# A change to a kernel

A Trainium2 kernel in raw Bass. Each change is traced through the code before it is run; then its result is given, and at the end why.

## The inputs

From the reference program:

~~~python
kernel_name = 'mk_xattn_ffn_d2_seqx_r4_0da4d4'
~~~

The reference program's inputs, by name, type and shape:

~~~text
x: float32 [16, 112, 256]
ctx_1024: float32 [16, 375, 256]
L0_xattn_Wqkv: float32 [256, 768]
L0_xattn_bqkv: float32 [768]
L0_xattn_Wqkv_aux: float32 [256, 768]
L0_xattn_bqkv_aux: float32 [768]
L0_xattn_Wo: float32 [256, 256]
L0_xattn_bo: float32 [256]
L0_xattn_g: float32 [16]
L0_ffn_W1: float32 [8, 256, 512]
L0_ffn_b1: float32 [8, 512]
L0_ffn_W2: float32 [8, 512, 256]
L0_ffn_b2: float32 [8, 256]
L0_ffn_Wr: float32 [256, 8]
L0_ffn_br: float32 [8]
L1_xattn_Wk: float32 [256, 256]
L1_xattn_Wv: float32 [256, 256]
L1_xattn_bv: float32 [256]
L1_xattn_Wq: float32 [256, 256]
L1_xattn_bq: float32 [256]
L1_xattn_Wo: float32 [256, 256]
L1_xattn_bo: float32 [256]
L1_ffn_Wg: float32 [256, 16]
L1_ffn_w1: float32 [16, 256, 1024]
L1_ffn_w2: float32 [16, 1024, 256]
~~~

## The kernel

This version passes the check below. Parts that the changes do not touch are left out, as marked.

~~~python
import math
from contextlib import ExitStack
import concourse.bass as bass
from concourse import mybir
F32 = mybir.dt.float32
BF16 = mybir.dt.bfloat16
I32 = mybir.dt.int32
ALU = mybir.AluOpType
ACT = mybir.ActivationFunctionType
AX = mybir.AxisListType.X
B, T, D = 16, 112, 256
S = 375
H, DH = 16, 16
KC, NC = 125, 3
CHUNKS = ((0, 128), (128, 128), (256, S - 256))
KV = S + T
# ... lines 17 to 19 left out
NT = len(TERMS_Q)
QK = NT * DH
ROWS = QK + 6
HG = 4
P = 128
E0, F0 = 8, 512
# ... lines 26 to 33 left out
K_WORDS = H * KV // 2
STACK = K_WORDS + H * T // 2
# ... lines 36 to 69 left out
    def real(self):
        return self.looped() or 0 <= self.c < self.n
# ... lines 72 to 88 left out
def program(nc, a, out):
    with ExitStack() as ctx:
# ... lines 91 to 94 left out
        def sem(name):
            handle = nc.alloc_semaphore(name=name)
            if g.phase_sems is not None:
                g.phase_sems.append(handle)
            return handle
# ... lines 100 to 102 left out
        def keep_busy(to, times):
            for _ in range(times):
                nc.tensor.matmul(to[:, 0:P], g.ident[:, :], g.ident[:, :], start=True, stop=True)
        g.sb, g.sem, g.dram, g.keep_busy = sb, sem, dram, keep_busy
        g.psum = ctx.enter_context(nc.psum_tensor("psum", [P, 8, 512], F32))
        g.bank = [g.psum[:, k, :] for k in range(8)]
        g.xs = sb("xs", [T, B, D])
# ... lines 110 to 123 left out
        g.s_w0 = sem("experts0_loaded")
        g.s_w2 = sem("experts0_down_loaded")
        g.s_qk = sem("qk_loaded")
        g.s_vo = sem("vo_loaded")
        g.s_biases = sem("biases_loaded")
        g.s_b1 = sem("b1_loaded")
        g.s_b2 = sem("b2_loaded")
        g.s_zero = sem("sorted_cleared")
# ... lines 132 to 134 left out
        g.s_made = [sem(f"made_loaded{p}") for p in range(2)]
        g.s_rows = [sem(f"rows_loaded{p}") for p in range(2)]
# ... lines 137 to 139 left out
        g.s_ring1 = [sem(f"w1_loaded{k}") for k in range(4)]
        g.s_ring2 = [sem(f"w2_loaded{k}") for k in range(4)]
# ... lines 142 to 155 left out
def ffn0_views(g):
# ... lines 157 to 168 left out
    g.b2 = part(E0 * D, "p (e d) -> p e d", e=E0)
def attention0(nc, a, g_):
    sem, dram, psum, bank, xs, ident, ident16 = g_.sem, g_.dram, g_.psum, g_.bank, g_.xs, g_.ident, g_.ident16
    neg_half, eps = g_.neg_half, g_.eps
    with ExitStack() as phase:
# ... lines 174 to 191 left out
        g_wide = early([P, H])
        inv_gate = early([P, 2, H])
        gate = early([P, 2, H])
# ... lines 195 to 202 left out
        k_parts = [early([P, 3, 2, KV], BF16) for p in range(2)]
        q_parts = [sb(f"q_parts{p}", [P, 3, 2, T], BF16) for p in range(2)]
        k_rest = early([P, 2, KV])
        q_rest = sb("q_rest", [P, 2, T])
        k_stack = [g_.stacks[0:ROWS, p, 0:K_WORDS].bitcast(BF16).rearrange("r (h n) -> r h n", h=H) for p in range(3)]
        q_stack = [g_.stacks[0:ROWS, p, K_WORDS:STACK].bitcast(BF16).rearrange("r (h n) -> r h n", h=H) for p in range(3)]
        k_flat = [k_stack[p].rearrange("r h n -> r (h n)") for p in range(3)]
        q_flat = [q_stack[p].rearrange("r h t -> r (h t)") for p in range(3)]
        v = [early([P, NC + 1, H, 2 * DH]) for p in range(2)]
        neg_max = sb("neg_max", [T, 2, H])
        max_rest = sb("max_rest", [T, 2, H])
        max_parts = sb("max_parts", [T, 2, 3, H], BF16)
        mt = sb("mt", [QK, T], BF16)
        probs = [sb(f"probs{k}", [P, 4, T]) for k in range(PROBS - 2)] + [early([P, 4, T]) for k in range(2)]
        pv = [sb(f"pv{u}", [P, 2, 2, T]) for u in range(2)]
        inv_sum = [sb(f"inv_sum{u}", [T, H]) for u in range(2)]
# ... lines 219 to 221 left out
        sides = normed[0:ROWS, :, :, :].rearrange("t g s d -> t (g s d)").bitcast(BF16)[:, 0:KV]
        bv = [probs[o][0:T, :, :].rearrange("t j q -> t (j q)")[:, 0:D] for o in range(2)]
        bv_mix, bv_t = mixed_rows[:, :, :].rearrange("t u d -> t (u d)"), mixed
        g_.b1_rows = early([E0 * (F0 // P), P])
        r = router0(nc, g_, phase, bank[4], lambda n: bank[3 if n.c >= LATE else 5][0:T, 0:E0])
        bias_rows = r.rows[0][0:3, 0:D]
        bias_turned = r.rows[1][0:3, 0:D].rearrange("r (a n) -> r a n", a=2)
        nexts_i = sb("nexts_i", [1, E0], I32)
        def slot(k, n):
            return w_p[0:1, k // 6, k // 2 % 3, k % 2, 0:n]
        sizes = dict(tile_no=TILES, edges=ROW_TILES, regions=E0, one_row=E0, taken=E0, tiles_of=E0, tiles_to=E0,
                     owner=TILES, start=TILES, local=TILES, inside=TILES, offset=TILES)
        table = {name: slot(k, n) for k, (name, n) in enumerate(sizes.items())}
        passed = k_rest[0:1, 0, 0:TILES * E0].rearrange("t (j e) -> t j e", e=E0)
        ends = k_rest[0:1, 1, 0:TILES * E0].rearrange("t (j e) -> t j e", e=E0)
        over = k_rest[0:1, 0, 2 * P:2 * P + E0 * ROW_TILES].rearrange("t (e r) -> t e r", e=E0)
        PAD = P + 2 * T
        def pad(engine, experts):
            engine.wait_ge(s["nexts_ready"], 1)
            empty = g_.empty[0:PAD // 4, :].rearrange("p (o n) -> p o n", o=1).broadcast_to((PAD // 4, 4, ROW0))
            for e in experts:
# ... lines 243 to 249 stand in the diff
            high_done rest_done mid_done low_done scored max_done msplit mt_mm mt_ready
            logits_mm exp_done pv_done pv_out turned_mm inverted scaled mixed_made mixed_mm mixed_ready wo_mm x1_ready
            dve_turns pool_turns sp_turns
            table_made totals nexts_ready padded table_step b1_mm b1_made""".split()}
        s_spill = [sem(f"ct_spilled{p}") for p in range(2)]
        s_ctx = [sem(f"ctx_loaded{p}") for p in range(2)]
        s_stack = [sem(f"stack_ready{p}") for p in range(3)]
        s_mr = [sem(f"max_ready{p}") for p in range(2)]
        block = phase.enter_context(nc.Block(no_gpsimd_drain=True))
        def home(b):
            return 4 if b.c == 1 else 0
        def side(n):
            return 4 if n.c == 0 else 0
        def copy_queries(engine, b, part):
            for t in range(NT):
                if TERMS_Q[t] == part:
                    engine.dma_start(q_stack[b.third][t:QK:NT, :, :], q_parts[b.parity][:, part, :, :]).then_inc(s_stack[b.third], 16)
        @block.sync
        def _(sp):
            def load_context(n):
                rows = a["ctx_1024"][n.at()]
                whole = rows[:, 0:2 * P, :].rearrange("o (c k) d -> k (o c) d", k=P)
                sp.dma_start(ctx_in[n.parity][:, 0:2, :], whole).then_inc(s_ctx[n.parity], 16)
                sp.dma_start(ctx_in[n.parity][0:CHUNKS[2][1], 2, :], rows[:, 2 * P:S, :].rearrange("o k d -> k (o d)")).then_inc(s_ctx[n.parity], 16)
            sp.dma_start(xs[:, 0, :], a["x"][0]).then_inc(s["x0_loaded"], 16)
            load_context(Item(0, 0, B))
            sp.dma_start(bias_rows[0:2, :], a["L0_xattn_bqkv"][0:2 * D].rearrange("(r n) -> r n", r=2)).then_inc(s["bias_loaded"], 16)
            sp.dma_start(bias_rows[2:3, :], a["L0_xattn_bqkv_aux"][D:2 * D].rearrange("(r n) -> r n", r=1)).then_inc(s["bias_loaded"], 16)
            sp.dma_start(xs[:, 1, :], a["x"][1]).then_inc(s["x1_loaded"], 16)
            def load_rows(first, end, done):
                sp.dma_start(xs[:, first:end, :], a["x"][first:end].rearrange("b t d -> t b d")).then_inc(s[done], 16)
            def load_expert(e):
                to_1 = g_.w1[:, e.at(), :, :].rearrange("p o k f -> p (o k) f")
                sp.dma_start(to_1, a["L0_ffn_W1"][e.at()].rearrange("o (k p) f -> p (o k) f", p=P)).then_inc(g_.s_w0, 16)
            def copy_keys(b, part):
# ... lines 285 to 297 stand in the diff
                sp.dma_start(g_.ct_dram[b.at()].rearrange("o p a n -> p (o a) n"), ct[b.parity][:, :, :]).then_inc(s_spill[b.parity], 16)
            def step(b):
                if (b + 1).real() and b.c != 1:
                    if b.c >= 1:
                        sp.wait_ge(s["ct_mm"], b.count())
                        sp.sem_inc(s["sp_turns"], 1)
                    load_context(b + 1)
                if b.c == 0:
                    sp.dma_start(xs[:, 2, :], a["x"][2]).then_inc(s["x2_loaded"], 16)
                    load_sides()
                    sp.wait_ge(s["ct_mm"], 1)
                    sp.sem_inc(s["sp_turns"], 1)
                    load_context(b + 2)
                    spill(b)
                if b.c == 3:
                    load_rows(FEW, B, "x5_loaded")
                if b.real():
                    if (b - 3).real():
                        sp.wait_ge(s["logits_mm"], (b - 3).count(16, 16))
                    sp.wait_ge(s["high_done"], b.count(6, 5))
                    copy_queries(sp, b, 0)
                    sp.wait_ge(s["high_done"], b.count(6, 6))
                    copy_keys(b, 0)
                    sp.wait_ge(s["low_done"], b.count(2, 1))
                    copy_queries(sp, b, 1)
                    copy_queries(sp, b, 2)
                    sp.wait_ge(s["mid_done"], b.count(2, 2))
                    copy_keys(b, 1)
                    sp.wait_ge(s["low_done"], b.count(2, 2))
# ... lines 327 to 332 stand in the diff
                    load_expert(b - FIRST)
                if b.c == FIRST + E0:
                    sp.wait_ge(r.own["emptied"], 2)
                    sp.dma_start(g_.sorted0[E0 * REGION:E0 * REGION + P, :], g_.empty[:, :]).then_inc(g_.s_zero, 16)
            def load_down(first, end):
                for e in range(first, end):
                    sp.dma_start(g_.w2[:, e, :, :], a["L0_ffn_W2"][e].rearrange("(k p) d -> p k d", p=P)).then_inc(g_.s_w2, 16)
            def load_later(b):
                if b.c == B + 1:
                    sp.wait_ge(s["logits_mm"], 16 * (B - 2))
                    sp.wait_ge(s_mr[(B - 2) % 2], 16 * (1 + (B - 2) // 2))
                    load_down(0, E0 // 2)
                if b.c == 4:
                    for b_, n in ((g_.bq, "L1_xattn_bq"), (g_.bv, "L1_xattn_bv")):
                        for k in range(2):
                            sp.dma_start(b_[:, k:k + 1], a[n][k * P:(k + 1) * P].rearrange("(p o) -> p o", o=1)).then_inc(g_.s_biases, 16)
                    sp.dma_start(g_.row[:, :], a["L1_xattn_bo"].rearrange("(o n) -> o n", o=1).broadcast_to((T, D))).then_inc(g_.s_biases, 16)
                    sp.dma_start(g_.wg[:, :, :], a["L1_ffn_Wg"].rearrange("(k p) e -> p k e", p=P)).then_inc(g_.s_biases, 16)
                    sp.dma_start(g_.b1_rows, a["L0_ffn_b1"].rearrange("e (f p) -> (e f) p", p=P)).then_inc(g_.s_b1, 16)
                if b.c == B + 2:
                    pad(sp, range(0, 5))
                if b.c == B + 3:
                    sp.wait_ge(s["logits_mm"], 16 * B)
# ... lines 356 to 362 stand in the diff
            unrolled_steps(sp, whole_step)
            for p in range(2):
                sp.wait_ge(s_spill[p], 16 * B // 2)
            sp.wait_ge(g_.s_w0, 16 * E0)
            sp.wait_ge(g_.s_zero, 16)
        @block.gpsimd
        def _(pool):
            def ln(b):
                pool.wait_ge(s["ln_mv_ready"], b.count(1, 1))
                nc.gpsimd.tensor_tensor(ln_rstd[:, 0:1], ln_mv[:, 1:2], eps[0:T, :], ALU.add).then_inc(s["ln_eps_ready"], 1)
                pool.wait_ge(s["ln_eps_ready"], b.count(1, 1))
                nc.gpsimd.tensor_tensor(ln_rstd[:, 1:2], ln_rstd[:, 0:1], neg_half[0:T, :], ALU.pow).then_inc(s["ln_rstd_ready"], 1)
            pool.memset(neg_half[:, :], -0.5).then_inc(s["consts"], 1)
            pool.memset(eps[:, :], EPS).then_inc(s["consts"], 1)
            pool.memset(ident[:, :], 0.0).then_inc(s["consts"], 1)
            pool.memset(ident16[:, :], 0.0).then_inc(s["consts"], 1)
            pool.wait_ge(s["consts"], 4)
            for m in (ident, ident16):
                pool.affine_select(out=m[:, :], in_=m[:, :], compare_op=ALU.not_equal, fill=1.0, base=0,
                                   pattern=[[-1, P]], channel_multiplier=1).then_inc(s["consts"], 1)
            ln(Item(0, 0, B))
            pool.wait_ge(s["ln_rstd_ready"], 1)
            own, other = sides[QK:ROWS, S:KV], sides[QK:ROWS, 0:S]
            pool.memset(sides[QK:ROWS, :], 0.0).then_inc(s["sides_made"], 1)
            pool.wait_ge(s["sides_made"], 1)
            pool.affine_select(out=other, in_=other, compare_op=ALU.is_ge, fill=1.0, base=-3,
                               pattern=[[0, S]], channel_multiplier=1).then_inc(s["sides_made"], 1)
            pool.affine_select(out=own, in_=own, compare_op=ALU.is_ge, fill=1.0, base=2,
                               pattern=[[0, T]], channel_multiplier=-1).then_inc(s["sides_made"], 1)
            pool.wait_ge(s["sides_made"], 3)
            r.constants(pool)
            r.empty_rows(pool, g_.empty)
            def add_c(b):
                pool.wait_ge(s["xn_ready"], b.count(1, 1))
                row = xs[:, b.at(), :].rearrange("t o d -> t (o d)")
                nc.gpsimd.tensor_tensor(row, row, c_wide[:, :], ALU.add).then_inc(s["xc_ready"], 1)
            def step(b):
# ... lines 400 to 403 left out
                if (b - 2).real():
                    if not b.looped() and b.c == 2:
                        pool.wait_ge(s["c_ready"], 1)
# ... lines 407 to 430 left out
        def _(act):
            of_x, of_aux = (a[name].rearrange("(a p) n -> p a n", p=P) for name in ("L0_xattn_Wqkv", "L0_xattn_Wqkv_aux"))
            act.dma_start(w_aux[:, :, 0:D], of_aux[:, :, D:2 * D]).then_inc(s["wk_loaded"], 16)
            act.dma_start(w_x[:, :, 0:2 * D], of_x[:, :, 0:2 * D]).then_inc(s["w_loaded"], 16)
            act.wait_ge(s["consts"], 4)
            nc.scalar.copy(mt[:, 0:1], eps[0:QK, :])
            act.dma_start(w_aux[:, :, D:2 * D], of_aux[:, :, 2 * D:3 * D]).then_inc(s["wv_loaded"], 16)
            act.dma_start(w_x[:, :, 2 * D:3 * D], of_x[:, :, 2 * D:3 * D]).then_inc(s["wv_loaded"], 16)
            g_row = a["L0_xattn_g"].rearrange("(o h) -> o h", o=1)
            act.dma_start(g_wide[:, :], g_row.broadcast_to((P, H))).then_inc(s["out_loaded"], 16)
            for o, name in enumerate(("L0_xattn_bqkv", "L0_xattn_bqkv_aux")):
                row = a[name][2 * D:3 * D].rearrange("(o n) -> o n", o=1)
                act.dma_start(bv[o], row.broadcast_to((T, D))).then_inc(s["out_loaded"], 16)
            bo = a["L0_xattn_bo"].rearrange("(o n) -> o n", o=1)
            act.dma_start(wo[:, :, :], a["L0_xattn_Wo"].rearrange("(a p) n -> p a n", p=P)).then_inc(s["o_loaded"], 16)
            act.dma_start(c_wide[:, :], bo.broadcast_to((T, D))).then_inc(s["o_loaded"], 16)
# ... lines 447 to 451 left out
            def maxima_out(n):
# ... lines 453 to 455 left out
                nc.scalar.copy(mt[:, :], bank[side(n) + 3][0:QK, 256:256 + T // 2].bitcast(BF16)).then_inc(s["mt_ready"], 1)
                act.wait_ge(s["mt_ready"], n.count(1, 1))
                act.dma_start(q_stack[n.third][QK:ROWS, :, :], mt[:, :]).then_inc(s_mr[n.parity], 16)
# ... lines 459 to 461 left out
            def step(b):
# ... lines 463 to 497 left out
                if (b - 1).real():
                    n = b - 1
                    act.wait_ge(s["v01_mm"], n.count(1, 1))
                    nc.scalar.copy(v[n.parity][:, 0:2, :, 0:DH],
                                   bank[home(b)][:, :].rearrange("p (c h d) -> p c h d", c=2, h=H)).then_inc(s["v_ready"], 1)
                if (b - 4).real() and (b - 2).real():
                    r.copy_in(act, b - 4)
                if (b - 1).real():
                    act.wait_ge(s["v23_mm"], n.count(1, 1))
                    last_rows = CHUNKS[2][1]
                    nc.scalar.copy(v[n.parity][0:last_rows, 2, :, 0:DH],
                                   bank[home(b) + 1][0:last_rows, 0:D].rearrange("p (h d) -> p h d", h=H)).then_inc(s["v_ready"], 1)
                    nc.scalar.copy(v[n.parity][0:T, 3, :, 0:DH],
                                   bank[home(b) + 1][0:T, D:2 * D].rearrange("p (h d) -> p h d", h=H)).then_inc(s["v_ready"], 1)
# ... lines 512 to 514 left out
                if b.real():
                    if (b - 2).real():
                        act.wait_ge(s_stack[(b - 2).third], (b - 2).turn(192, 192, 3))
                    if not b.looped() and b.c == 0:
                        act.wait_ge(s["bias_ready"], 1)
# ... lines 520 to 522 left out
                    for h in range(2):
                        for o, high in enumerate((k_parts[b.parity][:, 0, h, S:KV], q_parts[b.parity][:, 0, h, :])):
# ... lines 525 to 532 left out
        def _(dve):
            def ln(b):
                if b.c in (0, 1, 2, 3, FEW):
                    dve.wait_ge(s[f"x{b.c}_loaded"], 16)
                row = xs[:, b.at(), :].rearrange("t o d -> t (o d)")
# ... lines 538 to 547 left out
            def heads_inside():
                for o, raw in ((2, w_aux[:, :, 0:D]), (0, w_x[:, :, 0:D]), (1, w_x[:, :, D:2 * D])):
                    if o == 2:
                        dve.wait_ge(s["wk_loaded"], 16)
                    if o == 0:
                        dve.wait_ge(s["bias_loaded"], 32)
                        nc.vector.tensor_copy(bias_turned[:, :, :].rearrange("r a (d h) -> r a d h", d=DH),
                                              bias_rows[:, :].rearrange("r (h a d) -> r a d h", a=2, d=DH)).then_inc(s["bias_made"], 1)
                        dve.wait_ge(s["w_loaded"], 16)
                    for c in range(2):
                        nc.vector.tensor_copy(w_p[:, c, o, :, :].rearrange("p a (d h) -> p a d h", d=DH),
                                              raw[:, c, :].rearrange("p (h a d) -> p a d h", a=2, d=DH)).then_inc(s["w_made"], 1)
                dve.wait_ge(s["bias_mm"], 1)
                nc.vector.tensor_copy(bias_t[:, :, :], bank[7][:, 0:6].rearrange("p (a o) -> p a o", a=2)).then_inc(s["bias_ready"], 1)
            heads_inside()
            def limit():
                dve.wait_ge(s["out_loaded"], 16 * 3)
                nc.vector.tensor_scalar(g_wide[:, :], g_wide[:, :], -80.0, 80.0, ALU.max, ALU.min).then_inc(s["g_limit"], 1)
            def gates():
                dve.wait_ge(s["g_exp"], 2)
                nc.vector.tensor_scalar(inv_gate[:, :, :], inv_gate[:, :, :], 1.0, None, ALU.add).then_inc(s["inv_gate_ready"], 1)
                dve.wait_ge(s["inv_gate_ready"], 1)
                nc.vector.reciprocal(gate[:, :, :], inv_gate[:, :, :]).then_inc(s["gate_step"], 1)
                dve.wait_ge(s["gate_step"], 1)
                for o in range(2):
                    row = bv[o].rearrange("t (h d) -> t h d", h=H)
                    wide = gate[0:T, o, :].rearrange("t (h o) -> t h o", o=1).broadcast_to((T, H, DH))
                    nc.vector.tensor_tensor(row, row, wide, ALU.mult).then_inc(s["gate_step"], 1)
                dve.wait_ge(s["gate_step"], 3)
                nc.vector.tensor_tensor(bv_mix[:, :], bv[0], bv[1], ALU.add).then_inc(s["bv_mix"], 1)
                for p in range(2):
                    for c in range(NC + 1):
# ... lines 580 to 585 stand in the diff
                dve.sem_inc(s["dve_turns"], 1)
                turned = bank[6 + u][0:T, :].rearrange("t (k d) -> t k d", k=H)
                nc.vector.reciprocal(inv_sum[u][:, :].rearrange("t (k o) -> t k o", o=1), turned[:, :, DH:DH + 1]).then_inc(s["inverted"], 1)
                dve.wait_ge(s["inverted"], n.count(2, u + 1))
                nc.vector.tensor_tensor(normed[:, :, :, :].rearrange("t g s (j d) -> t (g s j) d", d=DH), turned[:, :, 0:DH],
                                        inv_sum[u][:, :].rearrange("t (k o) -> t k o", o=1).broadcast_to((T, H, DH)), ALU.mult).then_inc(s["scaled"], 1)
                dve.wait_ge(s["scaled"], n.count(2, u + 1))
                nc.vector.tensor_tensor(mixed_rows[:, u, :].rearrange("t (g d) -> t g d", g=2), normed[:, :, 0, :], normed[:, :, 1, :],
                                        ALU.add).then_inc(s["mixed_made"], 1)
            def lay_out():
                step, vec = s["table_step"], nc.vector
                def wide(name, rows, to):
                    pattern = "t (o e) -> t o e" if rows else "t (j o) -> t j o"
                    return table[name].rearrange(pattern, o=1).broadcast_to(to)
                dve.wait_ge(s["totals"], 2)
                vec.tensor_copy(table["taken"], bank[7][0:1, 0:E0]).then_inc(step, 1)
                dve.wait_ge(step, 1)
                vec.tensor_tensor(over, wide("taken", False, (1, E0, ROW_TILES)), wide("edges", True, (1, E0, ROW_TILES)),
# ... lines 604 to 609 left out
                vec.tensor_tensor(passed, wide("tiles_to", True, (1, TILES, E0)), wide("tile_no", False, (1, TILES, E0)),
# ... lines 611 to 613 left out
                vec.tensor_tensor(ends, passed, wide("tiles_to", True, (1, TILES, E0)), ALU.mult).then_inc(step, 1)
# ... lines 615 to 632 left out
            def rest_qk(b):
                for h in range(2):
                    for o, (rest, high) in enumerate(((k_rest[:, h, S:KV], k_parts[b.parity][:, 0, h, S:KV]), (q_rest[:, h, :], q_parts[b.parity][:, 0, h, :]))):
# ... lines 636 to 638 left out
            def constant():
                dve.wait_ge(s["o_loaded"], 32)
                dve.wait_ge(s["c_mm"], 1)
                nc.vector.tensor_tensor(c_wide[:, :], bank[3][0:T, 0:D], c_wide[:, :], ALU.add).then_inc(s["c_ready"], 1)
            def step(b):
                for k in range(8):
                    if (b - 2).real():
# ... lines 646 to 653 left out
                        nc.vector.tensor_reduce(neg_max[:, 1, h:h + 2], psum[0:T, pair:pair + 2, S:KV], AX, ALU.max, negate=True).then_inc(s["max_done"], 1)
                    if (b - 4).real() and not (b - 2).real():
                        if k == 1 and b.c != B + 3:
                            r.stats(dve, b - 4, xs, s["x1_ready"])
                        if k == 5:
                            r.norm(dve, b - 4, xs)
                if (b - 2).real():
                    n = b - 2
                    dve.wait_ge(s["max_done"], n.count(8, 8))
                    if (n - 1).real():
                        dve.wait_ge(s["mt_mm"], n.count())
                    nc.vector.tensor_copy(max_parts[:, :, 0, :], neg_max[:, :, :]).then_inc(s["msplit"], 1)
                    dve.wait_ge(s["msplit"], n.count(4, 1))
                    nc.vector.tensor_tensor(max_rest[:, :, :], neg_max[:, :, :], max_parts[:, :, 0, :], ALU.subtract).then_inc(s["msplit"], 1)
                    dve.wait_ge(s["msplit"], n.count(4, 2))
                    nc.vector.tensor_copy(max_parts[:, :, 1, :], max_rest[:, :, :]).then_inc(s["msplit"], 1)
                    dve.wait_ge(s["msplit"], n.count(4, 3))
                    nc.vector.tensor_tensor(max_parts[:, :, 2, :], max_rest[:, :, :], max_parts[:, :, 1, :], ALU.subtract).then_inc(s["msplit"], 1)
                if (b - 4).real() and (b - 2).real():
# ... lines 673 to 680 stand in the diff
                if b.c == 1:
                    gates()
                if (b - 4).real():
                    r.choose(dve, b - 4, r.bias[:, :])
                if b.real():
                    if (b - 1).real():
                        dve.wait_ge(s["low_done"], b.count(2))
                    dve.wait_ge(s["high_done"], b.count(6, 1))
                    rest_k(b, 1)
                if (b - 4).real() and b.c != B + 2:
                    r.place_rows(dve, b - 4)
                    r.place_done(b - 4)
                if b.real():
                    dve.wait_ge(s["high_done"], b.count(6, 5))
                    rest_qk(b)
                    dve.wait_ge(s["high_done"], b.count(6, 6))
                    rest_k(b, 0)
# ... lines 698 to 707 left out
                if (b - 3).real():
# ... lines 709 to 711 left out
                    row = xs[:, n.at(), :].rearrange("t o d -> t (o d)")
                    nc.vector.tensor_tensor(row, bank[1][0:T, 0:D], row, ALU.add).then_inc(s["x1_ready"], 1)
                if b.c == B + 2:
                    r.stats(dve, b - 3, xs, s["x1_ready"])
# ... lines 716 to 727 left out
        def _(pe):
            pe.wait_ge(s["consts"], 6)
            g_.keep_busy(bank[6], 10)
            def turn_bias():
                pe.wait_ge(s["bias_made"], 1)
                for h in range(2):
                    last = nc.tensor.transpose(bank[7][:, 3 * h:3 * h + 3], bias_turned[:, h, :], ident[0:3, 0:3])
                last.then_inc(s["bias_mm"], 1)
# ... lines 736 to 740 left out
            def constant_row():
                pe.wait_ge(s["bv_t"], 1)
                pe.wait_ge(s["o_loaded"], 32)
# ... lines 744 to 756 left out
            def max_scores(n, k):
# ... lines 758 to 769 left out
                for j in range(2):
                    h = 2 * k + j
                    rows = min(P, (H - h) * T)
                    last = nc.tensor.matmul(bank[side(n) + 2 - 2 * (k % 2) + j][0:rows, 0:KV], q_flat[n.third][0:QK, h * T:h * T + rows],
                                            k_stack[n.third][0:QK, h, :], start=True, stop=True)
                last.then_inc(s["scored"], 1)
            def logits(n, k):
# ... lines 777 to 785 left out
                for j in range(4):
                    h = 4 * g + j
                    first = h * KV + lo
                    wide = min(P, H * KV - first)
                    last = nc.tensor.matmul(bank[4 + k % 2][0:wide, j * T:(j + 1) * T], k_flat[n.third][:, first:first + wide],
# ... lines 791 to 800 left out
                    col = (2 * (g % 2) + o) * T
                    last = nc.tensor.matmul(bank[6 + g // 2][32 * j:32 * j + 32, col:col + T], v[n.parity][0:keys, chunk, h, :],
                                            probs[k % PROBS][0:keys, j, :], start=(c <= 1), stop=(c == 0 or c == 3))
                last.then_inc(s["pv_done"], 1)
            def total(n):
                pe.wait_ge(r.s["placing"], n.count(3, 1))
                to = bank[7 if n.c == B - 1 else 2]
                nc.tensor.matmul(to[0:1, 0:E0], r.ones[:, 0:1], g_.acc[1 - n.parity][:, :], start=True, stop=True).then_inc(s["totals"], 1)
            def turn_context(b, h):
                for c, (lo, keys) in enumerate(CHUNKS):
                    last = nc.tensor.transpose(bank[home(b) + 1 + h][:, lo:lo + keys], ctx_in[b.parity][0:keys, c, h * P:(h + 1) * P],
                                               ident[0:keys, 0:keys])
                return last
            def keys_of(b, h):
                for a_ in range(2):
                    last = nc.tensor.matmul(bank[home(b) + (0, 3)[h]][:, 0:S], w_p[:, a_, 2, h, :], ct[b.parity][:, a_, :],
                                            start=(a_ == 0), stop=(a_ == 1))
# ... lines 818 to 825 stand in the diff
            def slots(b):
                n, ahead = b - 3, b - 2
                def keys(first, end):
                    if n.real():
                        for k in range(first, end):
                            logits(n, k)
                def maxima(first, end):
                    if ahead.real():
                        for k in range(first, end):
                            max_scores(ahead, k)
                def sums(first, end):
                    if n.real():
                        for k in range(first, end):
                            values(n, k)
                if n.c == B - 2:
                    first_logits(n)
                if n.c == 0:
# ... lines 843 to 885 left out
            def turn_maxima(n):
                pe.wait_ge(s["msplit"], n.count(4, 4))
                pe.wait_ge(s["max_done"], n.count(8, 8))
                nc.tensor.transpose(bank[side(n) + 3][0:QK, 256:256 + T // 2].bitcast(BF16), max_parts[:, :, :, :].rearrange("t s k h -> t (s k h)"),
                                    ident16[0:T, 0:T]).then_inc(s["mt_mm"], 1)
            def third_step(b):
# ... lines 892 to 902 left out
                values_of(v_n, 0)
                values_of(v_n, 1)
                max_scores(n, 2)
                pe.wait_ge(s["ct_ready"], b.count(2, 1))
                values_of(v_n, 2)
                max_scores(n, 3)
                values_of(v_n, 3)
                max_scores(n, 4)
                constant_row()
                max_scores(n, 5)
                pe.wait_ge(s["c_ready"], 1)
                keys_of(b, 1)
                max_scores(n, 6)
                pe.wait_ge(s["ct_ready"], b.count(2, 2))
                queries_of(b, 0)
                max_scores(n, 7)
                queries_of(b, 1)
# ... lines 920 to 925 stand in the diff
                    return
                slots(b)
                if b.real():
                    if (b - 2).real():
                        pe.wait_ge(s["max_done"], (b - 2).count(8, 7))
                    pe.wait_ge(s_ctx[b.parity], b.turn(32, 32))
                    turn_context(b, 1)
                if (b - 4).real() and not (b - 2).real():
                    r.turn(pe, b - 4, ident)
                if b.real():
                    pe.wait_ge(s["xn_ready"], b.count(1, 1))
                    if (b - 2).real():
                        pe.wait_ge(s["max_done"], (b - 2).count(8, 8))
                    turn_rows(b)
                    turn_context(b, 0).then_inc(s["ct_mm"], 1)
                    if b.c == 0:
                        turn_bias()
                if (b - 2).real():
                    turn_maxima(b - 2)
                if (b - 3).real():
                    turn(b - 3, 0)
                    turn(b - 3, 1)
# ... lines 948 to 954 stand in the diff
                        pe.wait_ge(s["wv_loaded"], 32)
                    if b.real():
                        pe.wait_ge(s["xt_ready"], b.count(1, 1))
                        pe.wait_ge(s["ct_ready"], b.count(2, 1))
                    else:
                        pe.wait_ge(s["max_done"], (b - 2).count(8, 8))
                    values_of(n, 0)
                    values_of(n, 1)
                    values_of(n, 2)
                    if (b - 4).real():
                        r.turn(pe, b - 4, ident)
                    values_of(n, 3)
                elif (b - 2).real():
                    r.turn(pe, b - 4, ident)
                if (b - 4).real():
                    r.score(pe, b - 4)
                if (b - 3).real():
                    turn_back(b - 3, 0)
                    if b.c > B:
                        g_.keep_busy(bank[2], 2)
# ... lines 975 to 977 left out
                    if b.c > B + 1:
                        g_.keep_busy(bank[2], 2)
                if b.real():
# ... lines 981 to 984 left out
                    if b.c == 0:
                        pe.wait_ge(s["w_made"], 2)
                    keys_of(b, 1)
                    if b.c == 0:
                        pe.wait_ge(s["w_made"], 6)
# ... lines 990 to 1007 left out
                if (b - 4).real() and not b.real():
                    if b.c == B + 3:
                        g_.keep_busy(bank[6], 4)
# ... lines 1011 to 1013 left out
                    if b.c == B:
                        g_.keep_busy(bank[2], 4)
                    if b.c == B + 1:
                        total(b - 4)
                    if b.c == B + 2:
                        pe.wait_ge(g_.s_b1, 16)
                        nc.tensor.transpose(bank[0][:, 0:E0 * (F0 // P)], g_.b1_rows[:, :], ident[0:E0 * (F0 // P), 0:E0 * (F0 // P)]).then_inc(s["b1_mm"], 1)
                        g_.keep_busy(bank[4], 8)
                    if b.c == B + 3:
                        total(b - 4)
                        g_.keep_busy(bank[4], 24)
            unrolled_steps(pe, step)
def batch_routing(nc, g, phase, experts, region, tag, scores, scored, counts, acc, expd=None, deep=2):
# ... lines 1027 to 1031 left out
    r.before = sb("before", [T, T], BF16)
# ... lines 1033 to 1045 left out
    s = {n: g.sem(f"{tag}_{n}") for n in "made steps chosen started counted placed placing over pool_turns".split()}
    scattered = [g.sem(f"{tag}_scattered{p}") for p in range(deep)]
# ... lines 1048 to 1128 left out
def router0(nc, g, phase, turn_bank, counts):
    def sb(name, shape, dt=F32):
        return g.sb(f"r0_{name}", shape, dt, phase)
    s = {n: g.sem(f"r0_{n}") for n in "loaded emptied stats mv eps rstd normed turned xt scored dve_turns".split()}
# ... lines 1133 to 1147 left out
    def stats(dve, n, xs, x_ready):
        dve.wait_ge(x_ready, n.count(1, 1))
        dve.sem_inc(s["dve_turns"], 1)
        nc.vector.bn_stats(r.stat[:, :], xs[:, n.at(), :].rearrange("t o d -> t (o d)")).then_inc(s["stats"], 1)
# ... lines 1152 to 1159 left out
    def norm(dve, n, xs):
        dve.wait_ge(s["rstd"], n.count(1, 1))
        if (n - 2).real():
            dve.wait_ge(r.scattered[n.parity], (n - 2).turn(16, 16))
            dve.wait_ge(s["turned"], (n - 2).count(1, 1))
        nc.vector.tensor_scalar(r.rows[n.parity][:, 0:D], xs[:, n.at(), :].rearrange("t o d -> t (o d)"), r.mv[:, 0:1], r.deviation[:, 1:2],
                                ALU.subtract, ALU.mult).then_inc(s["normed"], 1)
        nc.vector.tensor_copy(r.rows[n.parity][:, width - 1:width], r.number[:, n.at()])
# ... lines 1168 to 1184 left out
    r.empty_rows, r.stats, r.rstd, r.norm, r.turn, r.copy_in, r.score = empty_rows, stats, rstd, norm, turn, copy_in, score
    return r
def ffn0(nc, a, g):
    bank = g.bank
    K2 = F0 // P
    with ExitStack() as phase:
        b1, b2, w2, owner_i, offset_i = g.b1, g.b2, g.w2, g.owner_i, g.offset_i
        s = {n: g.sem("f0_" + n) for n in "x_mm x_copy w1_taken up hid down down_copy index_ready sp_turns pool_turns setup_mm setup_copy row_made".split()}
        s_in = [g.sem(f"f0_tile_loaded{k}") for k in range(4)]
        s_out = [g.sem(f"f0_tile_stored{p}") for p in range(2)]
        with ExitStack() as tiles:
# ... lines 1196 to 1204 left out
            spare = TILES % 2
            wo_t = hid[spare][:, :, :].rearrange("p f t -> p (f t)").rearrange("p (k d) -> p k d", k=2)
            bv_wide = xt2[spare][:, :, 0:T]
            def up_bank(j, f):
                return bank[4 * j.parity + f // 2]
            def tile_steps(engine, step):
                steps(engine, step, TILES, 6, TILES - 3, end, 4)
            block = nc.Block(no_gpsimd_drain=True)
            with block:
                @block.sync
                def _(sp):
                    def load(j):
                        at = sp.value_load(offset_i[0:1, j.at()], min_val=0, max_val=E0 * REGION)
                        if (j - 4).real():
                            sp.wait_ge(s["x_mm"], (j - 4).count(1, 1))
                            sp.wait_ge(s["index_ready"], (j - 4).count(1, 1))
                            sp.sem_inc(s["sp_turns"], 1)
# ... lines 1222 to 1227 stand in the diff
                        sp.dma_start(places, empty).then_inc(g.s_zero, 16)
                    def step(j):
                        if (j + 4).real():
                            load(j + 4)
                        if CLEAR_FROM <= j.c < CLEAR_FROM + E1 * C1 // P:
                            clear_places(j.c - CLEAR_FROM)
                        if j.c in (8, 10, 12, 14):
                            n = ("Wq", "Wk", "Wo", "Wv")[(j.c - 8) // 2]
                            loaded = g.s_qk if n in ("Wq", "Wk") else g.s_vo
                            sp.dma_start(g.weights[n], a["L1_xattn_" + n].rearrange("(k p) d -> p k d", p=P)).then_inc(loaded, 16)
                        if j.c % 2 == 1 and j.c < 16:
                            load_w(nc, sp, a, g, Item(0, j.c // 4, E1, 4), 1 + j.c // 2 % 2)
                    for c in range(end):
                        step(Item(0, c, TILES))
                    sp.wait_ge(g.s_zero, 16 * (1 + E1 * C1 // P))
                    sp.wait_ge(s_out[0], 16 * ((TILES + 1) // 2))
                    sp.wait_ge(s_out[1], 16 * (TILES // 2))
# ... lines 1245 to 1268 left out
                def _(act):
# ... lines 1270 to 1288 left out
                    def setup_copies():
                        act.wait_ge(s["down"], TILES - 1)
                        act.wait_ge(g.s_biases, 16 * 6)
                        nc.scalar.copy(bv_wide, g.bv[:, :].rearrange("p (k o) -> p k o", o=1).broadcast_to((P, 2, T))).then_inc(s["setup_copy"], 1)
# ... lines 1293 to 1303 left out
                def _(dve):
# ... lines 1305 to 1310 left out
                    def step(j):
                        if (j + 1).real():
                            take_weights(j + 1)
                        if not j.looped() and j.c == 1:
                            dve.wait_ge(g.s_b2, 16)
                        if (j - 1).real():
# ... lines 1317 to 1321 left out
                            nc.vector.tensor_tensor(y[n.parity][:, :], bank[6 + n.parity][:, 0:D],
                                                    b2[:, bass.ds(e, 1), :].rearrange("p o d -> p (o d)"), ALU.add).then_inc(s["down_copy"], 1)
# ... lines 1324 to 1327 left out
                def _(pe):
# ... lines 1329 to 1335 left out
                    g.keep_busy(bank[7], 6)
# ... lines 1337 to 1390 left out
                    g.keep_busy(bank[0], 8)
def attention1(nc, a, out, g):
    bank, xs, ident = g.bank, g.xs, g.ident
    with ExitStack() as phase:
# ... lines 1395 to 1398 left out
        def psem(name):
            return [g.sem(f"a1_{name}{p}") for p in range(2)]
# ... lines 1401 to 1414 left out
        s = {n: g.sem("a1_" + n) for n in """x2 stats2 mv2 eps2 rstd2 xn2 xc t2 xt2 q_mm q scored maxed
# ... lines 1416 to 1423 left out
        with block:
            @block.sync
            def _(sp):
# ... lines 1427 to 1436 left out
                def step(b):
# ... lines 1438 to 1450 left out
                    if (b - 3).real():
                        sp.wait_ge(s["x3"], (b - 3).count(1, 1))
                        sp.sem_inc(s["sp_turns"], 1)
                        sp.dma_start(out[(b - 3).at()].rearrange("o t d -> t (o d)"), xs[:, (b - 3).at(), :].rearrange("t o d -> t (o d)")).then_inc(s["x3_stored"], 16)
# ... lines 1455 to 1466 left out
            def _(pool):
                def ahead(b):
                    rstd_of(pool, b, 2, mv2, rstd2)
                    pool.wait_ge(s["xn2"], b.count(1, 1))
                    stream = xs[:, b.at(), :].rearrange("t o d -> t (o d)")
# ... lines 1472 to 1484 left out
            def _(act):
                def step(b):
# ... lines 1487 to 1530 left out
                    if (b - 3).real():
# ... lines 1532 to 1536 left out
                        nc.scalar.copy(rows[n.quarter][:, D:2 * D], xs[:, n.at(), :].rearrange("t o d -> t (o d)")).then_inc(s["rows"], 1)
                attention_steps(act, step)
            @block.vector
            def _(dve):
                def mean(b, k, stats, mv):
                    stream = xs[:, b.at(), :].rearrange("t o d -> t (o d)")
# ... lines 1543 to 1546 left out
                def norm(b, k, mv, rstd, xn, t_done, row_done=None):
                    stream = xs[:, b.at(), :].rearrange("t o d -> t (o d)")
                    dve.wait_ge(s[f"rstd{k}"], b.count(1, 1))
                    if (b - 2).real():
                        dve.wait_ge(t_done, (b - 2).count(1, 1))
                        if row_done is not None:
                            dve.wait_ge(row_done, (b - 2).count(1, 1))
                    nc.vector.tensor_scalar(xn[b.parity][:, :], stream, mv[:, 0:1], rstd[:, 1:2], ALU.subtract, ALU.mult).then_inc(s[f"xn{k}"], 1)
                def add_made(b):
                    stream = xs[:, b.at(), :].rearrange("t o d -> t (o d)")
# ... lines 1557 to 1562 left out
                norm(Item(0, 0, B), 2, mv2, rstd2, xn2, s["t2"])
                def step(b):
# ... lines 1565 to 1575 left out
                    if (b + 1).real():
                        norm(b + 1, 2, mv2, rstd2, xn2, s["t2"])
                    if (b - 2).real():
# ... lines 1579 to 1582 left out
                        stream = xs[:, n.at(), :].rearrange("t o d -> t (o d)")
# ... lines 1584 to 1600 left out
                    if (b - 2).real():
                        norm(b - 2, 3, mv3, rstd3, xn3, s["t3"], s["rows"])
                attention_steps(dve, step)
            @block.tensor
            def _(pe):
                def step(b):
                    if not b.looped() and b.c in (1, 2):
                        g.keep_busy(bank[7], 3)
# ... lines 1609 to 1646 left out
                    if (b - 3).real():
                        n = b - 3
                        if n.c == B - 1:
                            g.keep_busy(bank[0], 7)
# ... lines 1651 to 1672 left out
                    if (b - 4).real():
                        if b.real():
                            pe.wait_ge(s["q"], b.count(2, 2))
                        elif b.c == B + 3:
                            g.keep_busy(bank[0], 3)
# ... lines 1678 to 1688 left out
                g.keep_busy(bank[0], 10)
                attention_steps(pe, step)
                g.keep_busy(bank[0], 22)
# ... lines 1692 to 1699 left out
def ffn1(nc, a, out, g):
    bank = g.bank
    KF = F1 // P
    out_rows = out.rearrange("b t d -> (b t) d")
    s = {n: g.sem("f1_" + n) for n in "x_mm x_copy up hid_a hid_v down down_copy index_ready sp_turns pool_turns".split()}
    s_in = g.s_rows
    s_out = [g.sem(f"f1_rows_stored{p}") for p in range(2)]
    with ExitStack() as experts:
# ... lines 1708 to 1713 left out
        with block:
# ... lines 1715 to 1794 left out
            def _(pe):
# ... lines 1796 to 1802 left out
                g.keep_busy(bank[0], 2)
# ... lines 1804 to 1844 left out
~~~

## The check

Each version is built for the chip and then run in the instruction-level simulator with its race detector on. The run must end, and the outputs must be finite and agree with the reference within bounds. A version can fail by a data race, a semaphore race, a deadlock, NaN or inf, wrong values, a read of memory that it has not written, or a refusal by the build. The simulator fills memory that was never written with NaN and refuses most reads of bytes that still belong to an earlier tile.

## Change 1, to the kernel above

~~~diff
--- before.py
+++ after.py
@@ -243,7 +243,7 @@
                 at = engine.value_load(nexts_i[0:1, e:e + 1], min_val=0, max_val=E0 * REGION - PAD)
                 places = g_.sorted0[bass.ds(at, PAD), :].rearrange("(o p) n -> p o n", o=4)
                 engine.dma_start(places, empty).then_inc(s["padded"], 16)
-        s = {n: sem(n) for n in """consts wk_loaded w_loaded wv_loaded w_made bias_made bias_mm bias_ready x0_loaded x1_loaded x2_loaded x3_loaded x5_loaded bias_loaded out_loaded o_loaded sides_made sides_ready
+        s = {n: sem(n) for n in """consts wk_loaded w_loaded wv_loaded w_made bias_made bias_mm bias_ready x0_loaded x1_loaded x2_loaded x3_loaded x5_loaded bias_loaded out_loaded o_loaded sides_made sides_ready others_ready
             g_limit g_exp gate_step inv_gate_ready bv_mix bv_mm bv_t c_mm c_ready
             ln_stats_ready ln_mv_ready ln_eps_ready ln_rstd_ready xn_ready xc_ready
             xt_mm ct_mm xt_ready ct_ready v01_mm v23_mm v_ready qk_mm ka0_mm ka1_mm
@@ -285,13 +285,14 @@
                 for t in range(NT):
                     if TERMS_K[t] == part:
                         sp.dma_start(k_stack[b.third][t:QK:NT, :, :], k_parts[b.parity][:, part, :, :]).then_inc(s_stack[b.third], 16)
+            def load_side(p):
+                wide = sides[QK:ROWS, :].rearrange("k (o n) -> k o n", o=1).broadcast_to((ROWS - QK, H, KV))
+                sp.dma_start(k_stack[p][QK:ROWS, :, :], wide).then_inc(s["others_ready" if p else "sides_ready"], 16)
             def load_sides():
                 sp.dma_start(r.w[:, :, :], a["L0_ffn_Wr"].rearrange("(k p) e -> p k e", p=P)).then_inc(r.own["loaded"], 16)
                 sp.dma_start(r.bias[:, :], a["L0_ffn_br"].rearrange("(o e) -> o e", o=1).broadcast_to((T, E0))).then_inc(r.own["loaded"], 16)
                 sp.wait_ge(s["sides_made"], 3)
-                for p in range(3):
-                    wide = sides[QK:ROWS, :].rearrange("k (o n) -> k o n", o=1).broadcast_to((ROWS - QK, H, KV))
-                    sp.dma_start(k_stack[p][QK:ROWS, :, :], wide).then_inc(s["sides_ready"], 16)
+                load_side(0)
             def spill(b):
                 sp.wait_ge(s["ct_ready"], b.count(2, 2))
                 sp.sem_inc(s["sp_turns"], 1)
@@ -327,6 +328,9 @@
                     copy_keys(b, 2)
                     if b.c > 0:
                         spill(b)
+                    if b.c == 1:
+                        load_side(1)
+                        load_side(2)
                 if b.c == 0:
                     load_rows(3, FEW, "x3_loaded")
                 if FIRST <= b.c < FIRST + E0:
@@ -356,7 +360,6 @@
                     pad(sp, range(5, E0))
                     sp.wait_ge(s_mr[(B - 1) % 2], 16 * (1 + (B - 1) // 2))
                     load_down(E0 // 2, E0)
-                    sp.dma_start(g_.b2, a["L0_ffn_b2"].rearrange("(o e) d -> o e d", o=1).broadcast_to((P, E0, D))).then_inc(g_.s_b2, 16)
             def whole_step(b):
                 step(b)
                 load_later(b)
@@ -580,6 +583,9 @@
                         o = 0 if c == NC else 1
                         nc.vector.tensor_copy(v[p][:, c, :, DH:2 * DH], inv_gate[:, o, :].rearrange("k (h o) -> k h o", o=1).broadcast_to((P, H, DH))).then_inc(s["inv_gate_ready"], 1)
             def normalise(n, u):
+                if n.c == 0 and u == 0:
+                    dve.wait_ge(s["sides_ready"], 16)
+                    dve.wait_ge(s["others_ready"], 32)
                 dve.wait_ge(s["turned_mm"], n.count(2, u + 1))
                 if (n - 1).real():
                     dve.wait_ge(s["mixed_mm"], n.count(2))
@@ -673,8 +679,10 @@
                     r.stats(dve, b - 4, xs, s["x1_ready"])
                 if (b - 3).real():
                     normalise(b - 3, 0)
+                    if b.c == B + 1:
+                        r.norm(dve, b - 4, xs)
                     normalise(b - 3, 1)
-                if (b - 4).real() and (b - 2).real():
+                if (b - 4).real() and (b - 2).real() and b.c != B + 1:
                     r.norm(dve, b - 4, xs)
                 if (b + 1).real() and b.c != 2:
                     ln(b + 1)
@@ -818,8 +826,9 @@
                 last.then_inc(s[f"ka{h}_mm"], 1)
             def first_logits(n):
                 if n.c == 0:
-                    pe.wait_ge(s["c_ready"], 1)
-                    pe.wait_ge(s["sides_ready"], 48)
+                    pe.wait_ge(s["sides_ready"], 16)
+                if n.c == 1:
+                    pe.wait_ge(s["others_ready"], 32)
                 pe.wait_ge(s_mr[n.parity], n.turn(16, 16))
                 logits(n, 0)
                 logits(n, 1)
@@ -920,6 +929,7 @@
                 pe.wait_ge(s["v_ready"], v_n.count(3, 1))
                 keys_of(b, 0)
                 turn_maxima(n)
+                g_.keep_busy(bank[6], 5)
             def step(b):
                 if b.c == 2:
                     third_step(b)
@@ -948,7 +958,7 @@
                     if b.c == B + 2:
                         pe.wait_ge(s["nexts_ready"], 1)
                     if b.c > B:
-                        g_.keep_busy(bank[2], 2)
+                        g_.keep_busy(bank[2], 7 if b.c == B + 1 else 2)
                 if (b - 1).real():
                     n = b - 1
                     if n.c == 0:
@@ -1222,6 +1232,7 @@
                         sp.dma_start(x_in[j.quarter][:, :], g.sorted0[bass.ds(at, P), :]).then_inc(s_in[j.quarter], 16)
                     for c in range(4):
                         load(Item(0, c, TILES))
+                    sp.dma_start(b2, a["L0_ffn_b2"].rearrange("(o e) d -> o e d", o=1).broadcast_to((P, E0, D))).then_inc(g.s_b2, 16)
                     def clear_places(part):
                         places = g.sorted1[part * P:(part + 1) * P, :].rearrange("p (h n) -> p h n", h=2)
                         empty = g.empty[:, :].rearrange("p (o n) -> p o n", o=1).broadcast_to((P, 2, ROW0))
~~~

### Trace

1. Hunks in order, without judgement.
 - `s` gains one semaphore, `others_ready`.
 - SP: `load_side(p)` replaces the loop of three DMAs. `load_sides` issues only p = 0 (+16 on `sides_ready`).
 - SP at b.c == 1 issues p = 1 and 2 (+16 each on `others_ready`). Source `sides`, destination `k_stack[p][QK:ROWS]`.
 - SP: the `g_.b2` load leaves attention0's `load_later`.
 - DVE: `normalise(0, 0)` first waits `sides_ready` 16 and `others_ready` 32.
 - DVE: at b.c == B + 1, `r.norm` moves between the two `normalise` calls.
 - PE: `first_logits` loses the `c_ready` wait at n.c == 0, waits `sides_ready` 16 there, and waits `others_ready` 32 at n.c == 1.
 - PE: `third_step` ends with `keep_busy(bank[6], 5)`.
 - PE: `keep_busy(bank[2], ...)` runs 7 times instead of 2 at B + 1.
 - ffn0 SP: `b2` is loaded after the first four tile loads, on `g.s_b2`.

2. Semaphore counts. `sides_ready` now reaches 16 by one DMA, and both waiters ask for 16. `others_ready` reaches 32 by two DMAs, and both waiters ask for 32. The Trainium skill's DMA page warns that an intermediate value on a semaphore shared by DMAs in flight tells nothing. Only the complete total, 32, is used here, so no partial count can satisfy the wait. No printed wait for 48 remains.

3. Lifetime of the source. `sides` is a bitcast view of `normed[0:ROWS]`. Pool writes it and increments `sides_made` to 3, and SP waits for 3 in `load_sides` at b = 0, before any `load_side`. The DMAs for p = 1 and 2 now read it one step later. Can `normed` be overwritten during that read? Its printed writer is `normalise`, whose first call is `normalise(b - 3, 0)` at b = 3 with n.c = 0 and u = 0. The new waits stand ahead of the `tensor_tensor` into `normed`, so all three reads have landed. The write-after-read is closed directly on DVE.

4. Can those DVE waits hang? SP reaches `load_side(1)` at b = 1 after waits on `high_done`, `low_done`, `mid_done` and, in `spill`, `ct_ready` for item 1. Those come from work on item 1, which DVE, ACT and Pool do in their step 1. DVE waits at step 3. SP's later steps are not needed for the two DMAs. No cycle appears.

5. Readers of the destination. Item 0 uses third 0, item 1 third 1, item 2 third 2. `max_scores` reads only `[0:QK]`, so the rows QK:ROWS are first read by `logits`, through `k_flat[n.third]`. For item 0, `first_logits` waits `sides_ready` 16. For item 1 the wait is in `first_logits` under n.c == 1.
 Is `first_logits` called for item 1 at all? The call sites other than n.c == B - 2 are left out. If it is not called, another chain still has to exist. DVE waits `others_ready` 32 before it makes item 0's `mixed_made`. PE's `turn_back(0, ...)` in step 3 needs the mixed rows, and the slots of item 1 run in step 4. That covers a call in slots; a call at the end of step 3 passes the explicit wait. Item 2 is later still.
 `copy_keys` writes rows `t:QK:NT`, below QK, so it does not replace the sides afterwards.

6. The removed `c_ready` wait. It ordered PE behind DVE's `constant`, which reads bank 3. `third_step` still has `pe.wait_ge(s["c_ready"], 1)` before `keys_of(b, 1)`. `first_logits(0)` needs `s_mr`, whose data come from `turn_maxima(0)` at the end of `third_step`; on PE's in-order stream it therefore follows that wait. Pool keeps its own `c_ready` wait. The removed line was redundant.

7. `keep_busy(bank[6], 5)` at the end of `third_step`. It writes `bank[6][:, 0:128]` on all 128 partitions with start and stop. Who last used bank 6? `side(0)` is 4, so `max_scores(0, k)` writes bank 6 - 2*(k%2) + j: banks 6 and 7 for even k, 4 and 5 for odd k. The last use of bank 6 is k = 6, read by DVE reductions that increment `max_done`.
 The Trainium skill's PSUM page says that a TensorE write beside a VectorE or ScalarE access on the same bank and quadrant is a collision, so the reduction has to be finished. `turn_maxima(n)`, immediately before, waits `max_done` n.count(8, 8) = 8, all eight pairs. Its transpose goes to bank 7 and ACT's copy to `mt` reads bank 7, not 6.
 `home(2)` is 0, so context, keys and values of step 2 use banks 0 to 3. Step 1 used bank 6 for `turn_context(1, 1)` (4 + 1 + 1), but `max_scores(0, ...)` has already overwritten that bank.

8. What follows in bank 6? Item 0's `values` write `bank[6 + g // 2][32*j:32*j+32, ...]` with `start=(c <= 1)`. The first matmul in each quadrant has start set, so the `has_written` bits left by the busy matmuls are cleared over bank and quadrant before accumulation, as the PSUM page describes. The stale finite data in columns 0:128 are overwritten, not added to.

9. `keep_busy(bank[2], 7)` at B + 1. The place and columns are those of the two-trip version. In this step `turn_maxima(B - 1)` came earlier and waited `max_done` for all eight pairs, so the bank 2 maxima have been read. `total(b - 4)` writes bank 2 later on the same PE, with start. Could five more trips meet another engine's access that two trips avoided? An access to bank 2 from a later PE result waits for that later PE write; one to an earlier result must precede the first busy matmul. The count changes neither order.

10. `r.norm` at B + 1. Here b - 4 = B - 3 and b - 2 = B - 1 is real, so the old call would have run; the added `b.c != B + 1` prevents a second call. The count of `normed` is kept. Its waits: `rstd` for B - 3, following `r.stats` issued earlier in this DVE step; `scattered` and `turned` for B - 5, work of earlier steps. Does `rstd` depend on `normalise(B - 2, 1)`? The Pool order is left out; the printed statistics come from `xs` and `x1_ready`, and the chain through eps and rstd names no mixed row.
 On PE, `turn(b - 3, 0)` and `turn(b - 3, 1)` both precede `r.turn` in the `elif` branch, so PE does not need the norm before it feeds either `normalise`. `r.norm` writes `r.rows`, while `normalise` writes `normed`, `inv_sum` and `mixed_rows`. No new hazard shows.

11. `b2`. The first printed reader is ffn0's DVE add for n = j - 1, and `if not j.looped() and j.c == 1: dve.wait_ge(g.s_b2, 16)` precedes item 0's add. `g.s_b2` is created among the global semaphores, and one +16 remains. In SP the load comes after four `load` calls whose `(j - 4).real()` branch is false, so nothing blocks it. Its memory is a `part` view kept live through ffn0.
 Could attention0 still be using those bytes? The old load ran inside that phase behind `logits_mm` 16 * B; the new one runs in a later Block, after attention0's engine streams. The phase-exit lines are left out, but the move only makes the write later. No printed attention0 wait names `s_b2`.

12. Semaphore budget. The Trainium skill gives 256 per NeuronCore. One name is added, and the live total cannot be formed from the printed lines.

13. Weighing. The riskiest new access is DVE's first overwrite of `normed` beside the delayed reads of `sides`; `dve.wait_ge(s["others_ready"], 32)` closes it. Next is bank 6, closed by `max_done` 8 in `turn_maxima`. What remains is unseen: Pool's order around `rstd`, and the semaphore total. The forecast is a pass.

Verdict before the run: it passes the check (chance of passing: 87 in 100).

### Result

The version passed the check. It also gave the right result on a Trainium2 chip.

## Why change 1 passed

A near version failed with a semaphore race:

~~~text
SemaphoreRace: PE (I-4324) waits for semaphore $159 sides_ready >= 16, which can be met by SP (I-64) (incremented it to 16) and also by SP (I-111) (incremented it to 48): on hardware the wait may pass after either.
~~~

From that version to this one:

~~~diff
--- before.py
+++ after.py
@@ -244,5 +244,5 @@
                 places = g_.sorted0[bass.ds(at, PAD), :].rearrange("(o p) n -> p o n", o=4)
                 engine.dma_start(places, empty).then_inc(s["padded"], 16)
-        s = {n: sem(n) for n in """consts wk_loaded w_loaded wv_loaded w_made bias_made bias_mm bias_ready x0_loaded x1_loaded x2_loaded x3_loaded x5_loaded bias_loaded out_loaded o_loaded sides_made sides_ready
+        s = {n: sem(n) for n in """consts wk_loaded w_loaded wv_loaded w_made bias_made bias_mm bias_ready x0_loaded x1_loaded x2_loaded x3_loaded x5_loaded bias_loaded out_loaded o_loaded sides_made sides_ready others_ready
             g_limit g_exp gate_step inv_gate_ready bv_mix bv_mm bv_t c_mm c_ready
             ln_stats_ready ln_mv_ready ln_eps_ready ln_rstd_ready xn_ready xc_ready
@@ -288,5 +288,5 @@
             def load_side(p):
                 wide = sides[QK:ROWS, :].rearrange("k (o n) -> k o n", o=1).broadcast_to((ROWS - QK, H, KV))
-                sp.dma_start(k_stack[p][QK:ROWS, :, :], wide).then_inc(s["sides_ready"], 16)
+                sp.dma_start(k_stack[p][QK:ROWS, :, :], wide).then_inc(s["others_ready" if p else "sides_ready"], 16)
             def load_sides():
                 sp.dma_start(r.w[:, :, :], a["L0_ffn_Wr"].rearrange("(k p) e -> p k e", p=P)).then_inc(r.own["loaded"], 16)
@@ -585,5 +585,6 @@
             def normalise(n, u):
                 if n.c == 0 and u == 0:
-                    dve.wait_ge(s["sides_ready"], 48)
+                    dve.wait_ge(s["sides_ready"], 16)
+                    dve.wait_ge(s["others_ready"], 32)
                 dve.wait_ge(s["turned_mm"], n.count(2, u + 1))
                 if (n - 1).real():
@@ -828,5 +829,5 @@
                     pe.wait_ge(s["sides_ready"], 16)
                 if n.c == 1:
-                    pe.wait_ge(s["sides_ready"], 48)
+                    pe.wait_ge(s["others_ready"], 32)
                 pe.wait_ge(s_mr[n.parity], n.turn(16, 16))
                 logits(n, 0)
~~~

The easiest break was the count behind PE's first use of the side rows. In the near version all three `load_side` DMAs incremented `sides_ready`. PE waited for 16 for item 0, while DVE and PE also waited for 48. The message names PE (I-4324) waiting for 16 and two increments that can meet it: SP (I-64), taking the count to 16, and SP (I-111), taking it to 48.

The deciding rule comes from the message: the wait may pass after either. The Trainium skill's DMA page adds that each DMA's increment arrives in parts from independent engines, so increments of a later DMA in flight can fill the count before an earlier one has landed.

Here `then_inc(s["others_ready" if p else "sides_ready"], 16)` leaves one DMA on `sides_ready`, so 16 is that DMA's whole total. The other two share `others_ready`, and both of its waiters ask for 32, the total of both, so no partial count meets them.

`normed` holds the bytes of `sides`. In `normalise`, `wait_ge(s["sides_ready"], 16)` and `wait_ge(s["others_ready"], 32)` for item 0 hold DVE's first overwrite until all three reads have landed.

The trace in hindsight. The forecast was right. Step 2 decided it: one DMA for 16, two for 32, and no wait for a partial total. Step 3 closes the reuse of `normed`. Step 5 rested on left-out call sites of `first_logits`, step 8 on the left-out meaning of `c`, step 10 on the left-out Pool order around `rstd`, and step 11 on the left-out phase exit. The pass settles the doubt of step 12, since the build accepted the added semaphore, and found no race at those places in the simulator. The chip result was right for this version; the near version's effect on a chip is not run.

To carry over. When some DMAs of a group that shared one semaphore are issued later, check that every wait asks for the full total of the semaphore it names, or that each increment it does not count is ordered after the wait or after the increments it counts. An early wait for a part of the group that has no such order needs its own semaphore.
